# A change to a kernel

A Trainium2 kernel in Tile for eight cores. Each change is traced through the code before it is run; then its result is given, and at the end why.

## The inputs

From the reference program:

~~~python
kernel_name = 'mk_cond_resid_d1_seqx_r2_6301cc'
_drawn_inputs = setup_float32
def setup_float32(seed: int=0):
    np.random.seed(seed)
    _w = jnp.asarray
    def _rec_inputs():
        import jax
        import jax.numpy as jnp
        _rk = jax.random.key(0)
        x = -0.0002928 + 1 * jax.random.normal(jax.random.fold_in(_rk, 1), (8, 512, 512), jnp.float32)
        _lenS = 512 - jax.random.randint(jax.random.fold_in(_rk, 7), (8,), 0, max(1, 512 // 4) + 1, jnp.int32)
        _lenS2 = 512 - jax.random.randint(jax.random.fold_in(_rk, 8), (8,), 0, max(1, 512 // 4) + 1, jnp.int32)
        cond_1024 = 0.0061147 + 1.02565 * jax.random.normal(jax.random.fold_in(_rk, 11), (8, 512), jnp.float32)
        return (x, cond_1024)
    x, cond_1024 = _rec_inputs()
    def _L0_cond_setup():
        import jax, jax.numpy as jnp
        import numpy as np
        D_MODEL = 512
        NUM_HEADS = 16
        HEAD_DIM = D_MODEL // NUM_HEADS
        def _split_heads(t):
            B, S, _ = t.shape
            return t.reshape(B, S, NUM_HEADS, HEAD_DIM).transpose(0, 2, 1, 3)
        key = jax.random.key(0)
        ks = jax.random.split(key, 8)
        B, S = (4, 512)
        scale = 1.0 / np.sqrt(D_MODEL)
        return {'x': jax.random.normal(ks[0], (B, S, D_MODEL), jnp.float32), 'tokens': jax.random.normal(ks[1], (B, 1, D_MODEL), jnp.float32), 'Wq': jax.random.normal(ks[2], (D_MODEL, D_MODEL), jnp.float32) * scale, 'bq': jnp.zeros((D_MODEL,), jnp.float32), 'Wk': jax.random.normal(ks[3], (D_MODEL, D_MODEL), jnp.float32) * scale, 'bk': jnp.zeros((D_MODEL,), jnp.float32), 'Wv': jax.random.normal(ks[4], (D_MODEL, D_MODEL), jnp.float32) * scale, 'bv': jnp.zeros((D_MODEL,), jnp.float32)}
    _L0_cond_all = _L0_cond_setup()
    _L0_cond_in = {k: v for k, v in _L0_cond_all.items() if k in ('Wq', 'bq', 'Wk', 'bk', 'Wv', 'bv')}
    del _L0_cond_all
    return {'x': x, 'cond_1024': cond_1024, 'L0_cond_Wq': _L0_cond_in['Wq'], 'L0_cond_bq': _L0_cond_in['bq'], 'L0_cond_Wk': _L0_cond_in['Wk'], 'L0_cond_bk': _L0_cond_in['bk'], 'L0_cond_Wv': _L0_cond_in['Wv'], 'L0_cond_bv': _L0_cond_in['bv']}
def setup_float32(seed=0):
    import zlib
    import numpy as np
    out = dict(_drawn_inputs(seed))
    spreads = {'L0_cond_bq': (0.0, 0.38), 'L0_cond_bk': (0.0, 0.8), 'L0_cond_bv': (0.0, 0.1)}
    factors = {}
    for name, (base, spread) in spreads.items():
        noise = np.random.default_rng([zlib.crc32(name.encode()), seed]).standard_normal(out[name].shape)
        drawn = base * np.exp(spread * noise) if base else spread * noise
        out[name] = jnp.asarray(drawn.astype(out[name].dtype))
    for name, factor in factors.items():
        out[name] = (out[name] * factor).astype(out[name].dtype)
    return out
def setup_inputs():
    return {k: jnp.asarray(v).astype(jnp.bfloat16) for k, v in setup_float32(0).items()}
~~~

## The kernel

This version passes the check below.

~~~python
import math
import concourse.bass as bass
from concourse import mybir
from concourse.libnrt import (
    PhysicalAddress,
    get_dma_mask_from_physical,
    logical_to_physical_core_id,
)
from concourse.masks import make_identity
BF = mybir.dt.bfloat16
F32 = mybir.dt.float32
ACT = mybir.ActivationFunctionType
ALU = mybir.AluOpType
ENG = mybir.EngineType
R = 8
S = 512
D = 512
H = 16
HD = 32
P = 128
NT = S // P
NG = 4
ARMS = 128
HP = P // 2
HS = S // 2
XW = S + 16
NREC = (NG * NT + 1) * 4
SUM_MIN, SUM_MAX = 1e-30, 1e30
C2 = 2 * P
def input_shard_spec():
    return {}
def _peer(arm, rank):
    lg = arm.logical - arm.logical % 8 + rank
    phys = logical_to_physical_core_id(lg, node_id_4=arm.node_id_4, trn_type="TRN2")
    return PhysicalAddress.from_phys(phys, node_id=arm.node_id_4)
def _mask(arm, src, dst):
    return get_dma_mask_from_physical(_peer(arm, src).phys, _peer(arm, dst).phys)
def kernel(tc, ins, outs):
    nc = tc.nc
    x, cond = ins["x"], ins["cond_1024"]
    wq, wk, wv = ins["L0_cond_Wq"], ins["L0_cond_Wk"], ins["L0_cond_Wv"]
    bq, bv = ins["L0_cond_bq"], ins["L0_cond_bv"]
    ov = outs[0][:, :, :].rearrange("r (t p) d -> p t r d", p=P)
    scale = 1.0 / math.sqrt(HD)
    with (
        tc.sbuf_pool(name="const", bufs=1) as const,
        tc.sbuf_pool(name="work", bufs=3) as work,
        tc.sbuf_pool(name="probs", bufs=1) as probs,
        tc.psum_pool(name="ps_s", bufs=2) as ps_s,
        tc.psum_pool(name="ps_m", bufs=2) as ps_m,
    ):
        recv_a = [const.tile([P, R, 2, C2], BF, name=f"recv_a{k}") for k in range(2)]
        recv_b = [const.tile([P if k < NT - 1 else HP, R, C2], BF, name=f"recv_b{k}") for k in range(NT + 1)]
        xT = const.tile([P, NT, XW], BF, name="xT")
        w0T = [const.tile([P, NT, P], BF, name=f"w0T{k}") for k in range(2)]
        wqT = const.tile([P, NT, D - P], BF, name="wqT")
        wkT = const.tile([P, NT, D - P], BF, name="wkT")
        wvT = const.tile([P, NT, D], BF, name="wvT")
        w0 = const.tile([P, 2, D], BF, name="w0")
        xs = const.tile([P, NT, D], BF, name="xs")
        bvb = const.tile([P, D], BF, name="bvb")
        xb = const.tile([P, NT, D], F32, name="xb")
        xs2 = const.tile([HP, C2], BF, name="xs2")
        xb2 = const.tile([HP, C2], F32, name="xb2")
        bqT = const.tile([P, NT], BF, name="bqT")
        vsb = [const.tile([P, NT, H // 2, HD + 1], BF, name=f"vsb{c}") for c in range(2)]
        ident = const.tile([P, P], BF, name="ident")
        junk = const.tile([P, S], BF, name="junk")
        dummy = const.tile([P, 1], F32, name="dummy")
        recs = const.tile([P, NREC], F32, name="recs")
        in_range = const.tile([P, NREC], F32, name="in_range")
        flags = const.tile([P, R], F32, name="flags")
        xn = const.tile([P, NT, D], BF, name="xn")
        q_all = const.tile([P, NG, S], BF, name="q_all")
        k_all = const.tile([P, NG, S], BF, name="k_all")
        v_all = const.tile([P, NT, H, HD + 1], BF, name="v_all")
        ones = const.tile([P, 1], F32, name="ones")
        unsafe = const.tile([1, 1], mybir.dt.int32, name="unsafe")
        def piece_a(q):
            return recv_a[q // 2][:, 0, q % 2]
        nc.vector.memset(dummy[:], 0.0)
        with tc.manual_schedule(engines={ENG.SP, ENG.Pool, ENG.Activation}):
            nc.sync.dma_start(w0[:, 1], wk[0:P, :])
            nc.scalar.dma_start(w0[:, 0], wq[0:P, :])
            make_identity(nc, ident[:])
            for arm in tc.SwitchCoreId([ENG.SP, ENG.Pool], n=ARMS):
                me = arm.logical % R
                nc.sync.dma_start_transpose(xT[:, :, HS:S], x[me, 0:HS])
                nc.sync.dma_start_transpose(xT[:, :, 0:HS], x[me, HS:])
                nc.gpsimd.dma_start(
                    xT[:, :, S], cond[me].rearrange("(t p) -> p t", p=P), allow_slow_non_contiguous=True
                )
            nc.scalar.activation(dummy[:], dummy[:], ACT.Exp)
            nc.scalar.dma_start(bqT[:], bq[:].rearrange("(t p) -> p t", p=P), allow_slow_non_contiguous=True)
            nc.sync.dma_start_transpose(wkT[:], wk[P:D, :])
            nc.sync.dma_start_transpose(wqT[:], wq[P:D, :])
            nc.sync.dma_start_transpose(wvT[:], wv[:, :])
            for arm in tc.SwitchCoreId([ENG.SP], n=ARMS):
                me = arm.logical % R
                nc.sync.dma_start(xs[:], x[me].rearrange("(t p) d -> p t d", p=P))
                nc.sync.dma_start(xs2[:], x[me, S - HP :, C2:])
            nc.sync.dma_start(bvb[:], bv[:].partition_broadcast(P))
        nc.vector.memset(junk[:], 0.0)
        nc.gpsimd.memset(recs[HP:, NREC - 8 :], 1.0)
        nc.gpsimd.memset(flags[:], float(NREC))
        nc.gpsimd.memset(ones[:], 1.0)
        for c in range(2):
            nc.gpsimd.memset(vsb[c][:, :, :, HD : HD + 1], 1.0)
        for t in range(NT):
            nc.gpsimd.tensor_tensor(xb[:, t], xs[:, t], bvb[:], op=ALU.add)
        nc.gpsimd.tensor_tensor(xb2[:], xs2[:], bvb[0:HP, C2:], op=ALU.add)
        qT = [const.tile([P, S], BF, name=f"qT{g}") for g in range(NG)]
        kT = [const.tile([P, S], BF, name=f"kT{g}") for g in range(NG)]
        where = {}
        def w_cols(n, g):
            if g == 0:
                return w0T[n]
            return (wqT, wkT)[n][:, :, (g - 1) * P : g * P]
        def proj(n, g, half):
            w = w_cols(n, g)
            c0, c1 = (0, HS) if half else (HS, S + (n == 0))
            ps = ps_m.tile([P, HS + 1], F32, name="ps", tag="m")
            for kt in range(NT):
                nc.tensor.matmul(ps[:, 0 : c1 - c0], w[:, kt], xT[:, kt, c0:c1], start=kt == 0, stop=kt == NT - 1)
            ts = slice(half * HS, (half + 1) * HS)
            if n == 0:
                if not half:
                    nc.vector.scalar_tensor_tensor(
                        qb[:, g : g + 1], bqT[:, g : g + 1], 2.0, ps[:, HS : HS + 1], op0=ALU.mult, op1=ALU.add
                    )
                nc.vector.tensor_scalar(qT[g][:, ts], ps[:, 0:HS], qb[:, g : g + 1], None, op0=ALU.add)
            elif g == 0 and not half:
                nc.scalar.copy(kT[g][:, ts], ps[:, 0:HS])
            else:
                nc.vector.tensor_copy(kT[g][:, ts], ps[:, 0:HS])
        def proj_v(t, c):
            c0 = (t * P + HS) % S
            pv = ps_m.tile([P, C2], F32, name="pv", tag="m")
            for kt in range(NT):
                nc.tensor.matmul(
                    pv[:], xT[:, kt, c0 : c0 + P], wvT[:, kt, c * C2 : (c + 1) * C2], start=kt == 0, stop=kt == NT - 1
                )
            nc.vector.tensor_copy(vsb[c][:, t, :, 0:HD], pv[:].rearrange("p (h d) -> p h d", d=HD))
        def block(g, kts, qts):
            return [(4 * g + hh, kts, qts) for hh in range(4)]
        lo2, hi2, all4 = (0, 1), (2, 3), (0, 1, 2, 3)
        banks = [b for kts, qts in ((lo2, lo2), (lo2, hi2), (hi2, lo2), (hi2, hi2)) for b in block(0, kts, qts)]
        for g, qts in ((1, lo2), (1, hi2), (2, lo2), (3, lo2), (2, hi2)):
            banks += block(g, lo2, qts) + block(g, hi2, qts)
        banks += block(3, all4, (2,)) + block(3, all4, (3,))
        tiles = [banks[0:2], banks[2:4], banks[4:6]]
        tiles += [banks[b : b + 3] for b in range(6, len(banks) - 4, 3)]
        tiles += [banks[-4:-1], banks[-1:]]
        sc_of, pt_of = {}, {}
        def scores(i):
            tile = tiles[i]
            if i == len(tiles) - 1:
                sc = ps_m.tile([P, 1, S], F32, name="sl", tag="m")
            else:
                sc = ps_s.tile([P, 3, S], F32, name="s")
            sc_of[i] = sc
            pt_of[i] = probs.tile([P, len(tile), S], BF, name=f"pt{i}")
            for m in range(max(len(kts) for _, kts, _ in tile)):
                for b, (hd, kts, qts) in enumerate(tile):
                    if m >= len(kts):
                        continue
                    r = slice(hd % 4 * HD, (hd % 4 + 1) * HD)
                    n = len(qts) * P
                    nc.tensor.matmul(
                        sc[:, b, m * n : (m + 1) * n],
                        kT[hd // 4][r, kts[m] * P : (kts[m] + 1) * P],
                        qT[hd // 4][r, qts[0] * P : (qts[0] + len(qts)) * P],
                        start=True,
                        stop=True,
                        skip_group_check=True,
                    )
                    for j, q in enumerate(qts):
                        where[hd, kts[m], q] = (i, b, m * n + j * P)
        def exps(i, rows=slice(0, P)):
            n = len(tiles[i])
            if rows == slice(0, P):
                nc.scalar.activation(pt_of[i][:], sc_of[i][:, 0:n], ACT.Exp, scale=scale)
            else:
                dst, src = (
                    a.rearrange("p b (k q) -> p (b k) q", q=P)[:, :, rows] for a in (pt_of[i][:], sc_of[i][:, 0:n])
                )
                nc.scalar.activation(dst, src, ACT.Exp, scale=scale)
        def weigh(*units):
            n = P if units[0][1] is None else HP
            if units[0] in ((NG * NT - 2, None), (NG * NT - 1, 1)):
                acc = ps_s.tile([n, 1, 4, HD + 1], F32, name="acc", tag="s")
            else:
                acc = ps_m.tile([n, len(units), 4, HD + 1], F32, name="acc", tag="m")
            for u, (i, k) in enumerate(units):
                lo = (k or 0) * HP
                for hh in range(4):
                    for kt in range(NT):
                        pt, b, col = where[i // NT * 4 + hh, kt, i % NT]
                        nc.tensor.matmul(
                            acc[:, u, hh],
                            pt_of[pt][:, b, col + lo : col + lo + n],
                            vsb[i // NT // 2][:, kt, 4 * (i // NT % 2) + hh],
                            start=kt == 0,
                            stop=kt == NT - 1,
                            skip_group_check=True,
                        )
            c0 = 4 * (units[0][0] + (units[0][1] or 0))
            rec = recs[0:n, c0 : c0 + 4 * len(units)].rearrange("p (u h o) -> p u h o", h=4, o=1)
            nc.vector.reciprocal(rec, acc[:, :, :, HD : HD + 1])
            tmp = work.tile([n, len(units), 4, HD], F32, name="tmp")
            nc.vector.tensor_tensor(
                tmp[:], acc[:, :, :, 0:HD], rec.broadcast_to([n, len(units), 4, HD]), op=ALU.mult
            )
            for u, (i, k) in enumerate(units):
                g, q = divmod(i, NT)
                cs = slice((g % 2) * P, (g % 2 + 1) * P)
                add = nc.vector if i >= 3 * NT else nc.gpsimd
                if g < 2:
                    parts = [(slice(0, n), piece_a(q), xb[:, q])]
                elif q < NT - 1:
                    parts = [(slice(0, n), recv_b[q][:, 0], xb[:, q])]
                elif k is None:
                    parts = [
                        (slice(j * HP, (j + 1) * HP), recv_b[q + j][:, 0], xb[j * HP : (j + 1) * HP, q]) for j in range(2)
                    ]
                else:
                    parts = [(slice(0, n), recv_b[q + k][:, 0], xb2[:] if k else xb[0:HP, q])]
                for rows, dst, res in parts:
                    if res.shape[1] == D:
                        res = res[:, g * P : (g + 1) * P]
                    else:
                        res = res[:, cs]
                    add.tensor_tensor(dst[:, cs], tmp[rows, u].rearrange("p h d -> p (h d)"), res, op=ALU.add)
        qb = const.tile([P, NG], F32, name="qb")
        with tc.collective(replica_groups=[list(range(R))], shared_outs=[t[:] for t in recv_a + recv_b + [flags]], sems=10) as cc:
            done = cc.sems[8]
            def exchange(*pieces):
                for arm in tc.SwitchCoreId([ENG.Pool, ENG.SP], n=ARMS):
                    me = arm.logical % R
                    if me == 0 and pieces[0][0] == 0:
                        cc.wait_entry_barrier(synchronizes=[t[:] for t in recv_a + recv_b + [flags]])
                    for slot, buf, stores in pieces:
                        if me:
                            to = _peer(arm, 0)
                            cc.remote_dma(
                                buf(me),
                                buf(0),
                                remote_sem=cc.sems[slot],
                                local_sem=done,
                                pid=to.pnc,
                                routing_id=to.rid,
                                dma_engine_mask=_mask(arm, me, 0),
                            )
                        else:
                            n = sum(bin(_mask(arm, r, 0)).count("1") for r in range(1, R))
                            cc.wait_inc(cc.sems[slot], n, acquire=[src for _, src in stores])
                            for dst, src in stores:
                                if dst is None:
                                    continue
                                nc.sync.dma_start(dst, src)
            def send_a(k):
                exchange(
                    (
                        k,
                        lambda r: recv_a[k][:, r].rearrange("p t c -> p (t c)"),
                        [(ov[:, 2 * k + t, :, 0:C2], recv_a[k][:, :, t]) for t in range(2)],
                    )
                )
            def send_b01():
                def piece(q):
                    return 2 + q, lambda r: recv_b[q][:, r], [(ov[:, q, :, C2:D], recv_b[q][:])]
                exchange(piece(0), piece(1))
            def send_b2():
                def half(j):
                    rows = slice(j * HP, (j + 1) * HP)
                    return 4 + j, lambda r: recv_b[2][rows, r], [(ov[rows, 2, :, C2:D], recv_b[2][rows])]
                exchange(half(0), half(1))
            def send_b3(j):
                b = recv_b[3 + j]
                exchange((6 + j, lambda r: b[:, r], [(ov[j * HP : (j + 1) * HP, 3, :, C2:D], b[:])]))
            with tc.manual_schedule(engines={ENG.PE, ENG.Activation, ENG.DVE}):
                def spin(n):
                    warm = ps_m.tile([P, HS], F32, name="warm", tag="m")
                    for _ in range(n):
                        nc.tensor.matmul(warm[:], junk[:, 0:P], junk[:, 0:HS], start=True, stop=True)
                spin(10)
                for n in (1, 0):
                    tp = ps_s.tile([P, NT, P], BF, name="tp", tag="s")
                    for kt in range(NT):
                        nc.tensor.transpose(tp[:, kt], w0[:, n, kt * P : (kt + 1) * P], ident[:])
                    nc.vector.tensor_copy(w0T[n][:], tp[:])
                spin(2)
                proj(1, 0, 0)
                proj(0, 0, 0)
                scores(0)
                exps(0)
                plan = [
                    [(proj, 0, 0, 1)],
                    [(proj, 1, 0, 1)],
                    [(proj, 1, 1, 0)],
                    [(proj, 0, 1, 0)],
                    [(proj, 1, 1, 1), (proj_v, 0, 0)],
                    [(proj, 0, 1, 1), (proj_v, 1, 0)],
                    [(proj_v, 2, 0), (proj_v, 3, 0)],
                    [(proj, 1, 2, 0), (weigh, (0, None))],
                    [(proj, 0, 2, 0), (weigh, (1, None))],
                    [(proj, 1, 2, 1), (weigh, (4, None))],
                    [(proj, 1, 3, 0), (weigh, (5, None)), (send_a, 0)],
                    [(proj, 0, 3, 0), (weigh, (2, None))],
                    [(proj, 1, 3, 1), (weigh, (3, None))],
                    [(proj, 0, 2, 1), (weigh, (6, None))],
                    [(proj_v, 0, 1), (weigh, (7, None)), (send_a, 1)],
                    [(proj_v, 1, 1), (proj, 0, 3, 1)],
                    [(proj_v, 2, 1), (proj_v, 3, 1)],
                    [(weigh, (8, None), (9, None))],
                    [(weigh, (12, None), (13, None)), (send_b01,)],
                    [(spin, 4)],
                ]
                n = len(tiles)
                for w, fill in enumerate(plan):
                    scores(w + 1)
                    exps(w + 1)
                    for f, *a in fill:
                        f(*a)
                scores(n - 2)
                weigh((10, None), (11, None))
                scores(n - 1)
                for rows in (slice(0, HP), slice(HP, P)):
                    for i in (n - 2, n - 1):
                        exps(i, rows)
                weigh((14, None))
                send_b2()
                for k in range(2):
                    weigh((15, k))
                    send_b3(k)
            nc.vector.tensor_scalar(in_range[:], recs[:], 1.0 / SUM_MAX, 1.0 / SUM_MIN, op0=ALU.max, op1=ALU.min)
            nc.vector.scalar_tensor_tensor(
                in_range[:], in_range[:], 1.0, recs[:], op0=ALU.mult, op1=ALU.is_equal, accum_out=flags[:, 0:1]
            )
            exchange((9, lambda r: flags[:, r : r + 1], [(None, flags[:])]))
            for arm in tc.SwitchCoreId([ENG.Pool], n=ARMS):
                me = arm.logical % R
                if me:
                    cc.wait_inc(
                        done,
                        9 * bin(_mask(arm, me, 0)).count("1"),
                        acquire_for_writing=[t[:, 0] for t in recv_a + recv_b],
                        block_collective=True,
                    )
        total = ps_m.tile([1, R], F32, name="total", tag="m")
        nc.tensor.matmul(total[:], ones[:], flags[:], start=True, stop=True)
        count = work.tile([1, 1], F32, name="count")
        nc.vector.tensor_reduce(count[:], total[:], axis=mybir.AxisListType.X, op=ALU.add)
        nc.vector.tensor_scalar(unsafe[:], count[:], float(R * P * NREC), None, op0=ALU.not_equal)
        redo = nc.values_load(unsafe[0:1, 0:1], min_val=0, max_val=1)
        with tc.If(redo > 0):
            nc.gpsimd.memset(v_all[:, :, :, HD : HD + 1], 1.0)
            with tc.For_i(0, R, 1) as b:
                nc.gpsimd.dma_start(xn[:], x[bass.ds(b, 1)].rearrange("o (t p) d -> p (o t) d", p=P))
                nc.gpsimd.dma_start(
                    xT[:, :, S : S + 1],
                    cond[bass.ds(b, 1)].rearrange("o (t p) -> p t o", p=P),
                    allow_slow_non_contiguous=True,
                )
                with tc.For_i(0, NT, 1) as t:
                    ts = bass.ds(t * P, P)
                    xt = ps_m.tile([P, NT, P], BF, name="xt", tag="m")
                    for kt in range(NT):
                        nc.tensor.transpose(xt[:, kt], xn[:, bass.ds(t, 1), kt * P : (kt + 1) * P], ident[:])
                    nc.vector.tensor_copy(xT[:, :, ts], xt[:])
                    va = ps_m.tile([P, D], F32, name="va", tag="m")
                    for kt in range(NT):
                        nc.tensor.matmul(va[:], xT[:, kt, ts], wvT[:, kt], start=kt == 0, stop=kt == NT - 1)
                    nc.vector.tensor_copy(
                        v_all[:, bass.ds(t, 1), :, 0:HD], va[:].rearrange("p (o h d) -> p o h d", o=1, d=HD)
                    )
                pb = ps_m.tile([P, NG], F32, name="pb", tag="m")
                for g in range(NG):
                    for kt in range(NT):
                        nc.tensor.matmul(
                            pb[:, g : g + 1], w_cols(0, g)[:, kt], xT[:, kt, S : S + 1], start=kt == 0, stop=kt == NT - 1
                        )
                nc.vector.scalar_tensor_tensor(qb[:], bqT[:], 2.0, pb[:], op0=ALU.mult, op1=ALU.add)
                for g in range(NG):
                    for n in range(2):
                        ps = ps_m.tile([P, S], F32, name="ps", tag="m")
                        for kt in range(NT):
                            nc.tensor.matmul(ps[:], w_cols(n, g)[:, kt], xT[:, kt, 0:S], start=kt == 0, stop=kt == NT - 1)
                        if n == 0:
                            nc.vector.tensor_scalar(q_all[:, g], ps[:], qb[:, g : g + 1], None, op0=ALU.add)
                        else:
                            nc.vector.tensor_copy(k_all[:, g], ps[:])
                with tc.For_i(0, NT, 1) as q, tc.For_i(0, NG, 1) as g:
                    row = work.tile([P, P], BF, name="row")
                    res = work.tile([P, P], F32, name="res")
                    gs, g1, q1 = bass.ds(g * P, P), bass.ds(g, 1), bass.ds(q, 1)
                    nc.vector.tensor_tensor(res[:], xn[:, q1, gs], bvb[:, gs], op=ALU.add)
                    for hh in range(4):
                        r = slice(hh * HD, (hh + 1) * HD)
                        sc = ps_s.tile([P, S], F32, name="sc", tag="s")
                        qh = work.tile([HD, P], BF, name="qh")
                        kh = work.tile([HD, S], BF, name="kh")
                        nc.vector.tensor_copy(qh[:], q_all[r, g1, bass.ds(q * P, P)].rearrange("p o c -> p (o c)"))
                        nc.gpsimd.tensor_copy(kh[:], k_all[r, g1, :].rearrange("p o c -> p (o c)"))
                        nc.tensor.matmul(sc[:], qh[:], kh[:], start=True, stop=True)
                        peak = work.tile([P, 1], F32, name="peak")
                        nc.vector.tensor_reduce(peak[:], sc[:], axis=mybir.AxisListType.X, op=ALU.max)
                        nc.vector.tensor_scalar(peak[:], peak[:], -scale, None, op0=ALU.mult)
                        pr = work.tile([P, S], BF, name="pr")
                        nc.scalar.activation(pr[:], sc[:], ACT.Exp, bias=peak[:], scale=scale)
                        prt = ps_m.tile([P, NT, P], BF, name="prt", tag="m")
                        for kt in range(NT):
                            nc.tensor.transpose(prt[:, kt], pr[:, kt * P : (kt + 1) * P], ident[:])
                        prs = work.tile([P, NT, P], BF, name="prs")
                        nc.vector.tensor_copy(prs[:], prt[:])
                        av = ps_m.tile([P, HD + 1], F32, name="av", tag="m")
                        for kt in range(NT):
                            nc.tensor.matmul(
                                av[:], prs[:, kt], v_all[:, kt, bass.ds(g * 4 + hh, 1)], start=kt == 0, stop=kt == NT - 1
                            )
                        inv = work.tile([P, 1], F32, name="inv")
                        nc.vector.reciprocal(inv[:], av[:, HD : HD + 1])
                        nc.vector.scalar_tensor_tensor(
                            row[:, r], av[:, 0:HD], inv[:], res[:, r], op0=ALU.mult, op1=ALU.add
                        )
                    nc.gpsimd.dma_start(
                        outs[0][bass.ds(b, 1), bass.ds(q * P, P), gs].rearrange("o p d -> p (o d)"), row[:]
                    )
~~~

## The check

Each version is built for the chip and then run in the instruction-level simulator with its race detector on. The run must end, and the outputs must be finite and agree with the reference within bounds. A version can fail by a data race, a semaphore race, a deadlock, NaN or inf, wrong values, a read of memory that it has not written, or a refusal by the build. The simulator fills memory that was never written with NaN and refuses most reads of bytes that still belong to an earlier tile. Tile gives a tile its slot at its first write; tiles of one tag take their slots in the order in which the code first writes them, while other ready work may be reordered; a deadlock over slots is found when the kernel is built.

## Change 1, to the kernel above

~~~diff
--- before.py
+++ after.py
@@ -46,7 +46,7 @@
         tc.sbuf_pool(name="const", bufs=1) as const,
         tc.sbuf_pool(name="work", bufs=3) as work,
         tc.sbuf_pool(name="probs", bufs=1) as probs,
-        tc.psum_pool(name="ps_s", bufs=2) as ps_s,
+        tc.psum_pool(name="ps_s", bufs=3) as ps_s,
         tc.psum_pool(name="ps_m", bufs=2) as ps_m,
     ):
         recv_a = [const.tile([P, R, 2, C2], BF, name=f"recv_a{k}") for k in range(2)]
@@ -118,19 +118,20 @@
             return (wqT, wkT)[n][:, :, (g - 1) * P : g * P]
         def proj(n, g, half):
             w = w_cols(n, g)
-            c0, c1 = (0, HS) if half else (HS, S + (n == 0))
+            c0, c1 = (0, HS) if half else (HS, S + (n == 0 and g > 0))
             ps = ps_m.tile([P, HS + 1], F32, name="ps", tag="m")
             for kt in range(NT):
                 nc.tensor.matmul(ps[:, 0 : c1 - c0], w[:, kt], xT[:, kt, c0:c1], start=kt == 0, stop=kt == NT - 1)
             ts = slice(half * HS, (half + 1) * HS)
             if n == 0:
-                if not half:
+                if g and not half:
                     nc.vector.scalar_tensor_tensor(
                         qb[:, g : g + 1], bqT[:, g : g + 1], 2.0, ps[:, HS : HS + 1], op0=ALU.mult, op1=ALU.add
                     )
-                nc.vector.tensor_scalar(qT[g][:, ts], ps[:, 0:HS], qb[:, g : g + 1], None, op0=ALU.add)
-            elif g == 0 and not half:
-                nc.scalar.copy(kT[g][:, ts], ps[:, 0:HS])
+                if g == 0 and not half:
+                    nc.scalar.activation(qT[g][:, ts], ps[:, 0:HS], ACT.Identity, bias=qb[:, g : g + 1])
+                else:
+                    nc.vector.tensor_scalar(qT[g][:, ts], ps[:, 0:HS], qb[:, g : g + 1], None, op0=ALU.add)
             else:
                 nc.vector.tensor_copy(kT[g][:, ts], ps[:, 0:HS])
         def proj_v(t, c):
@@ -141,56 +142,40 @@
                     pv[:], xT[:, kt, c0 : c0 + P], wvT[:, kt, c * C2 : (c + 1) * C2], start=kt == 0, stop=kt == NT - 1
                 )
             nc.vector.tensor_copy(vsb[c][:, t, :, 0:HD], pv[:].rearrange("p (h d) -> p h d", d=HD))
-        def block(g, kts, qts):
-            return [(4 * g + hh, kts, qts) for hh in range(4)]
         lo2, hi2, all4 = (0, 1), (2, 3), (0, 1, 2, 3)
-        banks = [b for kts, qts in ((lo2, lo2), (lo2, hi2), (hi2, lo2), (hi2, hi2)) for b in block(0, kts, qts)]
+        blocks = [(0, lo2, lo2), (0, lo2, hi2), (0, hi2, lo2), (0, hi2, hi2)]
         for g, qts in ((1, lo2), (1, hi2), (2, lo2), (3, lo2), (2, hi2)):
-            banks += block(g, lo2, qts) + block(g, hi2, qts)
-        banks += block(3, all4, (2,)) + block(3, all4, (3,))
-        tiles = [banks[0:2], banks[2:4], banks[4:6]]
-        tiles += [banks[b : b + 3] for b in range(6, len(banks) - 4, 3)]
-        tiles += [banks[-4:-1], banks[-1:]]
-        sc_of, pt_of = {}, {}
-        def scores(i):
-            tile = tiles[i]
-            if i == len(tiles) - 1:
-                sc = ps_m.tile([P, 1, S], F32, name="sl", tag="m")
-            else:
-                sc = ps_s.tile([P, 3, S], F32, name="s")
-            sc_of[i] = sc
-            pt_of[i] = probs.tile([P, len(tile), S], BF, name=f"pt{i}")
-            for m in range(max(len(kts) for _, kts, _ in tile)):
-                for b, (hd, kts, qts) in enumerate(tile):
-                    if m >= len(kts):
-                        continue
-                    r = slice(hd % 4 * HD, (hd % 4 + 1) * HD)
-                    n = len(qts) * P
+            blocks += [(g, lo2, qts), (g, hi2, qts)]
+        blocks += [(3, all4, (2,)), (3, all4, (3,))]
+        def scores(w):
+            g, kts, qts = blocks[w]
+            n = len(qts) * P
+            sc = [ps_s.tile([P, 2, S], F32, name="s") for _ in range(2)]
+            pt = [probs.tile([P, 2, S], BF, name=f"pt{w}_{j}") for j in range(2)]
+            for m, kt in enumerate(kts):
+                for hh in range(4):
+                    r = slice(hh * HD, (hh + 1) * HD)
                     nc.tensor.matmul(
-                        sc[:, b, m * n : (m + 1) * n],
-                        kT[hd // 4][r, kts[m] * P : (kts[m] + 1) * P],
-                        qT[hd // 4][r, qts[0] * P : (qts[0] + len(qts)) * P],
+                        sc[hh // 2][:, hh % 2, m * n : (m + 1) * n],
+                        kT[g][r, kt * P : (kt + 1) * P],
+                        qT[g][r, qts[0] * P : qts[0] * P + n],
                         start=True,
                         stop=True,
                         skip_group_check=True,
                     )
                     for j, q in enumerate(qts):
-                        where[hd, kts[m], q] = (i, b, m * n + j * P)
-        def exps(i, rows=slice(0, P)):
-            n = len(tiles[i])
-            if rows == slice(0, P):
-                nc.scalar.activation(pt_of[i][:], sc_of[i][:, 0:n], ACT.Exp, scale=scale)
-            else:
-                dst, src = (
-                    a.rearrange("p b (k q) -> p (b k) q", q=P)[:, :, rows] for a in (pt_of[i][:], sc_of[i][:, 0:n])
-                )
-                nc.scalar.activation(dst, src, ACT.Exp, scale=scale)
+                        where[4 * g + hh, kt, q] = (pt[hh // 2], hh % 2, m * n + j * P)
+            if w < len(blocks) - 1:
+                for j in range(2):
+                    nc.scalar.activation(pt[j][:], sc[j][:], ACT.Exp, scale=scale)
+                return
+            for qs in (slice(0, HP), slice(HP, P)):
+                for j in range(2):
+                    dst, src = (a[:].rearrange("p b (k q) -> p (b k) q", q=P)[:, :, qs] for a in (pt[j], sc[j]))
+                    nc.scalar.activation(dst, src, ACT.Exp, scale=scale)
         def weigh(*units):
             n = P if units[0][1] is None else HP
-            if units[0] in ((NG * NT - 2, None), (NG * NT - 1, 1)):
-                acc = ps_s.tile([n, 1, 4, HD + 1], F32, name="acc", tag="s")
-            else:
-                acc = ps_m.tile([n, len(units), 4, HD + 1], F32, name="acc", tag="m")
+            acc = ps_m.tile([n, len(units), 4, HD + 1], F32, name="acc", tag="m")
             for u, (i, k) in enumerate(units):
                 lo = (k or 0) * HP
                 for hh in range(4):
@@ -198,7 +183,7 @@
                         pt, b, col = where[i // NT * 4 + hh, kt, i % NT]
                         nc.tensor.matmul(
                             acc[:, u, hh],
-                            pt_of[pt][:, b, col + lo : col + lo + n],
+                            pt[:, b, col + lo : col + lo + n],
                             vsb[i // NT // 2][:, kt, 4 * (i // NT % 2) + hh],
                             start=kt == 0,
                             stop=kt == NT - 1,
@@ -289,50 +274,37 @@
                     for kt in range(NT):
                         nc.tensor.transpose(tp[:, kt], w0[:, n, kt * P : (kt + 1) * P], ident[:])
                     nc.vector.tensor_copy(w0T[n][:], tp[:])
+                pb = ps_m.tile([P, 1], F32, name="pb", tag="m")
+                for kt in range(NT):
+                    nc.tensor.matmul(pb[:], w0T[0][:, kt], xT[:, kt, S : S + 1], start=kt == 0, stop=kt == NT - 1)
+                nc.vector.scalar_tensor_tensor(qb[:, 0:1], bqT[:, 0:1], 2.0, pb[:], op0=ALU.mult, op1=ALU.add)
                 spin(2)
                 proj(1, 0, 0)
                 proj(0, 0, 0)
                 scores(0)
-                exps(0)
+                proj(0, 0, 1)
+                proj(1, 0, 1)
                 plan = [
-                    [(proj, 0, 0, 1)],
-                    [(proj, 1, 0, 1)],
-                    [(proj, 1, 1, 0)],
-                    [(proj, 0, 1, 0)],
-                    [(proj, 1, 1, 1), (proj_v, 0, 0)],
-                    [(proj, 0, 1, 1), (proj_v, 1, 0)],
-                    [(proj_v, 2, 0), (proj_v, 3, 0)],
-                    [(proj, 1, 2, 0), (weigh, (0, None))],
-                    [(proj, 0, 2, 0), (weigh, (1, None))],
-                    [(proj, 1, 2, 1), (weigh, (4, None))],
-                    [(proj, 1, 3, 0), (weigh, (5, None)), (send_a, 0)],
-                    [(proj, 0, 3, 0), (weigh, (2, None))],
-                    [(proj, 1, 3, 1), (weigh, (3, None))],
-                    [(proj, 0, 2, 1), (weigh, (6, None))],
-                    [(proj_v, 0, 1), (weigh, (7, None)), (send_a, 1)],
-                    [(proj_v, 1, 1), (proj, 0, 3, 1)],
-                    [(proj_v, 2, 1), (proj_v, 3, 1)],
-                    [(weigh, (8, None), (9, None))],
+                    [(proj, 1, 1, 0), (proj, 0, 1, 0)],
+                    [(proj, 1, 1, 1), (proj, 0, 3, 0)],
+                    [(proj, 0, 1, 1), (proj_v, 0, 0)],
+                    [(proj_v, 1, 0), (proj_v, 2, 0)],
+                    [(proj_v, 3, 0), (proj_v, 0, 1)],
+                    [(proj, 1, 2, 0), (proj, 0, 2, 0), (weigh, (0, None))],
+                    [(proj, 1, 2, 1), (weigh, (1, None)), (weigh, (4, None))],
+                    [(proj, 1, 3, 0), (proj, 0, 3, 1), (weigh, (5, None)), (send_a, 0)],
+                    [(proj, 1, 3, 1), (weigh, (2, None), (3, None))],
+                    [(proj, 0, 2, 1), (weigh, (6, None), (7, None)), (send_a, 1)],
+                    [(proj_v, 1, 1), (proj_v, 2, 1)],
+                    [(proj_v, 3, 1), (weigh, (8, None), (9, None))],
                     [(weigh, (12, None), (13, None)), (send_b01,)],
-                    [(spin, 4)],
+                    [(weigh, (10, None), (11, None))],
+                    [(weigh, (14, None)), (send_b2,), (weigh, (15, 0)), (send_b3, 0), (weigh, (15, 1)), (send_b3, 1)],
                 ]
-                n = len(tiles)
                 for w, fill in enumerate(plan):
                     scores(w + 1)
-                    exps(w + 1)
                     for f, *a in fill:
                         f(*a)
-                scores(n - 2)
-                weigh((10, None), (11, None))
-                scores(n - 1)
-                for rows in (slice(0, HP), slice(HP, P)):
-                    for i in (n - 2, n - 1):
-                        exps(i, rows)
-                weigh((14, None))
-                send_b2()
-                for k in range(2):
-                    weigh((15, k))
-                    send_b3(k)
             nc.vector.tensor_scalar(in_range[:], recs[:], 1.0 / SUM_MAX, 1.0 / SUM_MIN, op0=ALU.max, op1=ALU.min)
             nc.vector.scalar_tensor_tensor(
                 in_range[:], in_range[:], 1.0, recs[:], op0=ALU.mult, op1=ALU.is_equal, accum_out=flags[:, 0:1]
~~~

### Trace

1. The diff, hunk by hunk.
 - Pool `ps_s` goes from 2 to 3 buffers.
 - `proj`: column S is dropped for g 0; qb's column 0 is no longer made there. The first qT half moves to ScalarE with `ACT.Identity`, and the first kT half moves to VectorE.
 - `block`, `tiles`, `sc_of`, `pt_of` and `exps` go. `blocks` and a `scores(w)` with two two-bank tiles per block come in.
 - `weigh`: every acc is in `ps_m`, tag "m"; pt is now a tile object.
 - Driver: a new `pb` matmul group and qb write, and a new `plan` that also holds the tail.

2. PSUM space. A "s" tile was `[P, 3, S]` F32, 6 KiB or 3 banks, times 2, making 6 banks. It is now `[P, 2, S]`, 2 banks, times 3, making 6 banks. `tp` is 1 KiB and shares tag "s", as does the redo `sc`. The old kernel could only fit if `name="s"` and `tag="s"` were one tag, since two tags would exceed 8 banks; the same tag holds now. `ps_m` adds 2 banks: `[P, 257]` F32 is 1028 bytes and a two-unit acc is 2·4·33·4 = 1056 bytes. Total is 8 banks, which fits.

3. SBUF for probabilities. `blocks` has 4 + 10 + 2 = 16 entries. Each makes two `[P, 2, S]` BF tiles of 2 KiB, so 64 KiB. Before, 64 banks of 1 KiB made 64 KiB. No growth.

4. Is qb column 0 written before it is read? `pb` sums w0T[0] against `xT[:, kt, S : S + 1]`, four matmuls with start on the first and stop on the last. It follows the loop `for n in (1, 0)`, so both w0T are written. Then the DVE line writes `qb[:, 0:1]` from bqT (SBUF) and pb (one PSUM input, which is legal). The first reader is `bias=qb[:, g : g + 1]` in `proj(0, 0, 0)`, traced later, so Tile adds the DVE-to-ACT wait. For g 1..3 the half 0 call writes the column: (0,1,0), (0,3,0), (0,2,0) precede (0,1,1), (0,3,1), (0,2,1). Closed by program order.

5. Shapes in `proj`. With n=0, g=0, half=0, `S + (n == 0 and g > 0)` is 512, so 256 columns are written and `ps[:, 0:HS]` reads exactly these; column 256 is not read because of `if g and not half`. The Identity takes PSUM in, bf16 SBUF out and a `[P,1]` F32 bias, a form the Trainium skill allows for ACTIVATE (`func(scale * in + bias)`), with identity named among the cheap functions. The value is still q + 2bq + cond·Wq.

6. Does each block find its operands? Fill w comes after `scores(w + 1)`.
 - Block 0 (g0, k low, q low) uses the two projections before it. Blocks 1..3 need proj(0,0,1) and proj(1,0,1), both before `plan`.
 - Block 4 needs (1,1,0) and (0,1,0): fill 0. Block 5 needs (1,1,1): fill 1. Block 6 needs (0,1,1): fill 2.
 - Block 8 needs (1,2,0), (0,2,0): fill 5, after scores(6). Block 9 needs (1,2,1): fill 6.
 - Block 10 needs (1,3,0) in fill 7 and (0,3,0) in fill 1. Block 11 needs (1,3,1): fill 8, just after scores(9).
 - Block 12 needs (0,2,1): fill 9. Block 14 needs (0,3,1): fill 7.
 `plan` has 15 entries, so scores reach block 15. Nothing is read early.

7. Does each weigh find its probabilities and values? vsb[0] is complete in fill 4, and unit 0 is in fill 5 with blocks 0 and 2 done. Unit 4 in fill 6 needs blocks 4 and 5, done through block 7. Units 2, 3 need blocks 1, 3. Units 6, 7 in fill 9 need blocks 6, 7. vsb[1]: t 0 in fill 4, t 1 and 2 in fill 10, t 3 in fill 11 directly before units 8, 9. Units 12, 13 need blocks 10, 11; units 10, 11 in fill 13 need blocks 12, 13; 14 needs 14; 15 needs 15. All keys of `where` exist.

8. recs coverage. Pairs begin at c0 of 8, 24, 32, 48, 40 and cover eight columns; singles 0, 1, 4, 5, 14 cover four each; (15,0) covers 60..64 and (15,1) 64..68, with the upper rows preset to 1.0. All 68 columns are filled, so the flags count stays valid.

9. Slots of tag "s": does a cycle exist? tp, tp take slots 0, 1; block 0 takes slot 2 and then slot 0 after the first DVE copy of tp. In general a score tile waits for the exp of the tile three before. Block w+1's first tile waits for block w−1's second exp, its second for block w's first exp. Those exps need only matmuls already earlier on PE, and ACT runs them in order. First writes go hh 0 (sc[0]), then hh 2 (sc[1]), matching tile order. No cycle.

10. Slots of tag "m": warm, pb, warm, then the ps tiles. The second ps tile waits at most on readers of work earlier in PE order. The last accs, 14, (15,0), (15,1), rotate through two slots; the third waits for the DVE reads of 14, which wait on no later PE work. tmp has three slots; Pool adds and the switches keep the same send order, and each send follows its adds. Ranks other than 0 do not wait on rank 0's stores.

11. Could row tiles clash in one PSUM bank? Head hh uses rows 32·hh and writes `sc[hh // 2][:, hh % 2]`: four different banks. m=1 returns to the same bank with the same row tile. A reused slot changes row pair, but only after the exp has read it. start=True only clears bits, and no group here accumulates across columns.

12. Last block: `n` is 128, four k tiles fill 512 columns per bank. `p (b k) q` merges, since the bank step of 512 is 4·128. The slices of 64 queries write all of pt, and `col + lo` with lo 0 or 64 stays in the half that weigh needs. The generator is unpacked at once, so j and qs are current.

13. Sends: send_a(0) after units 0,1,4,5; send_a(1) after 2,3,6,7; b01 after 8,9,12,13; b2 after 10 and 14; b3(0) after 11 and (15,0); b3(1) after (15,1). Slots and semaphore counts are untouched.

14. Forecast: no fault found. The riskiest new access is the ACT read of `qb[:, 0:1]`, closed by the DVE write after `pb`; the next is the three-slot rotation, closed by step 9. It should pass.

Verdict before the run: it passes the check (chance of passing: 90 in 100).

### Result

The version passed the check.

## Why change 1 passed

A near version read memory that it had not written, or went out of bounds:

~~~text
concourse.bass_interp.WorkerFailure: Worker process crashed during simulation: 1 (exit code 1), 2 (exit code 1), 3 (exit code 1), 4 (exit code 1), 5 (exit code 1), 6 (exit code 1), 7 (exit code 1), 8 (exit code 1)
Worker 1 raised RuntimeError: Attempt to read data for sbuf tensor qb_820 (id: 48) accessed memory that's uninitialized
(The other workers' errors are in this exception's `raised`, and on stderr.)
~~~

From that version to this one:

~~~diff
--- before.py
+++ after.py
@@ -287,5 +287,5 @@
                 plan = [
                     [(proj, 1, 1, 0), (proj, 0, 1, 0)],
-                    [(proj, 1, 1, 1), (proj, 0, 3, 1)],
+                    [(proj, 1, 1, 1), (proj, 0, 3, 0)],
                     [(proj, 0, 1, 1), (proj_v, 0, 0)],
                     [(proj_v, 1, 0), (proj_v, 2, 0)],
@@ -293,5 +293,5 @@
                     [(proj, 1, 2, 0), (proj, 0, 2, 0), (weigh, (0, None))],
                     [(proj, 1, 2, 1), (weigh, (1, None)), (weigh, (4, None))],
-                    [(proj, 1, 3, 0), (proj, 0, 3, 0), (weigh, (5, None)), (send_a, 0)],
+                    [(proj, 1, 3, 0), (proj, 0, 3, 1), (weigh, (5, None)), (send_a, 0)],
                     [(proj, 1, 3, 1), (weigh, (2, None), (3, None))],
                     [(proj, 0, 2, 1), (weigh, (6, None), (7, None)), (send_a, 1)],
~~~

The easiest place to break is the split of `qb` by column. In `proj`, only the call with `half` 0 and `g > 0` takes the extra column, through `S + (n == 0 and g > 0)`, and writes `qb[:, g : g + 1]` under `if g and not half`. The call with `half` 1 only reads that column. So for each of groups 1 to 3 the `half` 0 entry must come first in `plan`, because Tile orders a read after the writes that the code traced before it.

In the passing version group 3 has `(proj, 0, 3, 0)` in the second entry and `(proj, 0, 3, 1)` in the eighth. Group 1 has (0,1,0) before (0,1,1), and group 2 has (0,2,0) before (0,2,1). Column 0 is written from `pb` before `proj(0, 0, 0)` reads it as a bias.

The near version swapped the two group 3 entries. Its `proj(0, 3, 1)` ran `tensor_scalar` with `qb[:, 3:4]` before anything had written that column, and the simulator stopped on uninitialized memory in `qb_820`. The message names the tensor and not the instruction; the swapped pair is the cause, since only these entries differ and the other order passed. The rule comes from the code, and the message shows the consequence.

On a chip. No chip run of this version is shown, and a pass in the simulator leaves that open.

The trace in hindsight. The forecast was right. Steps 4 and 6 decided it: step 4 lists (0,3,0) before (0,3,1) as the writer of qb's column, which is exactly what the near version reversed, and step 6 places (0,3,0) in fill 1 and (0,3,1) in fill 7.

Step 11 is false in "four different banks. m=1 returns to the same bank with the same row tile" only if a bank were shared; recounted, heads 0 to 3 do take two banks in each of two tiles, so it stands. 

The pass settles, for the build and the simulator, the slot rotation of steps 9 and 10 and the eight-bank space sum of step 2. Step 2 leaned on the old kernel's fit to infer that `name="s"` and `tag="s"` share slots.

To carry over. When one call of a helper writes a shared column and a later call only reads it, check after any reordering of a plan list that, for each group, the writing call still comes first.
